# A change to a kernel

A Trainium2 kernel in raw Bass. Each change is traced through the code before it is run; then its result is given, and at the end why.

## The inputs

The reference program's inputs, by name, type and shape:

~~~text
x: float32 [32, 32, 256]
ctx_1024: float32 [32, 257, 256]
mask_1x1xSxS2_fk1: float32 [1, 1, 32, 257]
L0_xattn_Wq: float32 [256, 256]
L0_xattn_bq: float32 [256]
L0_xattn_Wk: float32 [256, 256]
L0_xattn_bk: float32 [256]
L0_xattn_Wv: float32 [256, 256]
L0_xattn_bv: float32 [256]
L0_xattn_Wo: float32 [256, 256]
L0_xattn_bo: float32 [256]
L0_attn_Wqkv: float32 [256, 768]
L0_attn_conv_w: float32 [256, 16, 4]
L0_attn_conv_b: float32 [256]
L0_attn_null_k: float32 [1, 1, 256]
L0_attn_null_v: float32 [1, 1, 256]
L0_attn_W_out: float32 [256, 256]
L0_attn_b_out: float32 [256]
L0_ffn_router_w: float32 [8, 256]
L0_ffn_w1: float32 [8, 1024, 256]
L0_ffn_b1: float32 [8, 1024]
L0_ffn_w2: float32 [8, 256, 1024]
L0_ffn_b2: float32 [8, 256]
L1_xattn_Wq: float32 [256, 256]
L1_xattn_Wk: float32 [256, 256]
L1_xattn_Wv: float32 [256, 256]
L1_xattn_Wo: float32 [256, 256]
L1_xattn_q_norm_w: float32 [16]
L1_xattn_k_norm_w: float32 [16]
L1_ffn_w_gate: float32 [256, 8]
L1_ffn_w1: float32 [8, 256, 512]
L1_ffn_w3: float32 [8, 256, 512]
L1_ffn_w2: float32 [8, 512, 256]
~~~

## The kernel

This version passes the check below. Parts that the changes do not touch are left out, as marked.

~~~python
from contextlib import ExitStack
import concourse.bass as bass
import numpy as np
from concourse import mybir
F32 = mybir.dt.float32
U32 = mybir.dt.uint32
I32 = mybir.dt.int32
ALU = mybir.AluOpType
ACT = mybir.ActivationFunctionType
AX_X = mybir.AxisListType.X
P = 128
B, T, D = 32, 32, 256
S = 257
NH, HD = 16, 16
KC = D // P
NT = B * T // P
QB = P // T
QS = QB * S
# ... lines 19 to 21 left out
TOK = B * T
# ... lines 23 to 30 left out
CF = 4
NKEY = T // CF + 1
ROOT_STEPS = 12
MASK_VALUE = -3.0e38
# ... lines 35 to 41 stand in the diff
C_TILE = C_THR + NT
C_HEAD = C_TILE + NTILE
C_OWN = C_HEAD + D
C_FIRST = C_OWN + QB * NKEY
NCONST = C_FIRST + 1
HG = 3
KQ = QB * NKEY
V_BQ, V_BK, V_BV, V_CB, V_BO, V_NK, V_NV = 0, 2, 4, 6, 8, 10, 12
NVEC = 14
def shape_constants():
    c = np.zeros((P, NCONST), np.float32)
    p = np.arange(P)
    c[:, C_IDENT:C_IDENT + P] = np.eye(P)
# ... lines 55 to 61 stand in the diff
    d = np.arange(D)
    turn = (np.outer(d, d) % D) * (2 * np.pi / D)
    cs = np.concatenate([np.cos(turn), np.sin(turn)], 1).reshape(KC, P, 2 * D)
    c[:, C_CS:C_CS + KC * 2 * D] = cs.transpose(1, 0, 2).reshape(P, -1)
    turn = (np.outer(p % T, p % T) % T) * (2 * np.pi / T)
    mine = (p[:, None] // T == p[None] // T)
    c[:, C_BD:C_BD + P] = np.cos(turn) * mine
    c[:, C_BD + P:C_BD + 2 * P] = -np.sin(turn) * mine
    q = (p % T)[:, None]
    c[:, C_KEEP:C_KEEP + P] = (p[:, None] // T == p[None] // T) & (p[:, None] <= p[None])
    def rope(pos, theta):
        freqs = np.float32(theta) ** (-np.arange(0, HD, 2, dtype=np.float32) / np.float32(HD))
        ang = pos.astype(np.float32)[:, None] * freqs[None]
        return np.concatenate([np.cos(ang), np.cos(ang), -np.sin(ang), np.sin(ang)], 1) * HD ** 0.5
    c[:, C_RQ:C_RQ + 32] = rope(p % T, 32.0)
    for m in range(KW2 + 1):
        c[:, C_RK + 32 * m:C_RK + 32 * m + 32] = rope(P * m + p if m < KW2 else 0 * p + LASTKEY, 1000.0)
    c[:, C_IOTA:C_IOTA + E_] = np.arange(E_)[None]
    c[:, C_TRI:C_TRI + P] = p[:, None] < p[None]
    c[:, C_ONES:C_ONES + P] = 1.0
    c[:, C_THR:C_THR + NT] = P * np.arange(NT)[None]
    c[:, C_TILE:C_TILE + NTILE] = np.arange(NTILE)[None]
    c[:, C_HEAD:C_HEAD + D] = (p // KQ)[:, None] == (np.arange(D) // HD % HG)[None]
    b, j = np.divmod(np.arange(KQ)[None], NKEY)
    c[:, C_OWN:C_OWN + KQ] = np.where((b != (p // T)[:, None]) | ((j >= 1) & (q < CF * (j - 1) + CF - 1)), MASK_VALUE, 0.0)
    c[:, C_FIRST] = np.where(p % T == 0, float(T), 0.0)
# ... lines 88 to 102 left out
def perceiver_block(nc, io, out):
    ctx = ExitStack()
    with ctx:
        def sb(name, shape, dt=F32):
            return ctx.enter_context(nc.sbuf_tensor(name, shape, dt))
# ... lines 108 to 111 left out
        bank = [lower[:, i, :] for i in range(4)] + [upper[:, i, :] for i in range(4)]
        const = sb("const", [P, NCONST])
        vec = sb("vec", [P, NVEC])
        ident = const[:, C_IDENT:C_IDENT + P]
# ... lines 116 to 127 left out
        wo = [sb(f"wo{l}", [P, KC, D]) for l in range(2)]
        bo_bc = sb("bo_bc", [P, D])
        negmask = sb("negmask", [P, S])
        wqkv = sb("wqkv", [P, KC, 3 * D])
        wout = sb("wout", [P, KC, D])
        cw = sb("cw", [P, KC * CF, HD])
        normw = sb("normw", [P, 2, HD])
        ropew = sb("ropew", [P, 2 * HD * (2 + KW2)])
# ... lines 136 to 143 stand in the diff
                self.at = 0
            def take(self, *shape):
                n = int(np.prod(shape))
                v = arena[:, self.at:self.at + n]
# ... lines 148 to 152 left out
                return v.rearrange(f"p ({' '.join(names)}) -> p {' '.join(names)}",
# ... lines 154 to 156 left out
        wx_loaded = [sem(f"wx{l}_loaded") for l in range(2)]
# ... lines 158 to 188 left out
        dctx = [ar.take(KC, QB, LASTKEY) for _ in range(2)]
        ktb = [ar.take(KC, S) for _ in range(2)]
        vb = [ar.take(KW2, D) for _ in range(2)]
        kraw = [[ar.take(KW2, D) for _ in range(QB)] for _ in range(2)]
# ... lines 193 to 199 left out
        kss = ar.take(QB * KW2, NH)
        kr = ar.take(QB * KW2, NH)
        lss, lr = ar.take(NH), ar.take(NH)
        assert ar.at < 21024
        probT = [ar.take(KW2, 4, P) for _ in range(2)]
        parts_of = ar.take(P)
        assert ar.at < 21536
# ... lines 207 to 212 stand in the diff
        ar.at = sums_at
        pairs = ar.take(KC, 2, T)
        merged = ar.take(KC, T)
        negmax = [xsmall[:, 4 * i:4 * i + 4] for i in range(2)]
# ... lines 217 to 223 left out
        qr = sb("qr", [P, NT * NH])
        rope_q = ropew[:, 0:32]
        KEYS_AHEAD = (2, 8)
# ... lines 227 to 232 stand in the diff
            pair = (n + c - k2) // 2 if isinstance(n, int) else it + (k + c - k2) // 2
            return n + c, k2, (j + by) % QB, pair
        def there(n):
            return not isinstance(n, int) or 0 <= n < NT
        def batch(n, j):
            return QB * n + j
# ... lines 239 to 307 left out
        def _(sp):
            sp.dma_start(x[:, :, :], io["x"].rearrange("(t p) d -> p t d", p=P)).then_inc(x_loaded, 16)
            sp.dma_start(const[:, :], io["const"]).then_inc(const_loaded, 16)
            sp.dma_start(vec[:, :], io["vec"]).then_inc(const_loaded, 16)
            def cross_weights(l):
                for dst, src in ((wq[l], "q"), (wkv[l], "kv"), (wo[l], "o")):
                    sp.dma_start(dst[:, :, :], io[f"w{l}{src}"].rearrange("(c p) n -> p c n", p=P)).then_inc(wx_loaded[l], 16)
# ... lines 315 to 318 left out
            def cross_loads(l):
                load_ctx(l, 0, 0)
                load_ctx(l, 1, 1)
                if l == 0:
# ... lines 323 to 326 left out
                    for h in range(QB):
                        sp.dma_start(negmask[T * h:T * h + T, :], io["mask"]).then_inc(mask_loaded, 16)
                    sp.dma_start(bo_bc[:, :], io["bo"]).then_inc(mask_loaded, 16)
                    sp.dma_start(wqkv[:, :, :], io["wqkv"].rearrange("(c p) n -> p c n", p=P)).then_inc(wa_loaded, 16)
# ... lines 331 to 334 left out
                with sp.Fori(1, NT // 2) as it:
                    for k in range(2):
                        sp.wait_ge(xs[l]["kw"], (2 * it + k - 1) * QB * KW2)
                        sp.wait_ge(xs[l]["dc"], (2 * it + k - 1) * QB)
                        load_ctx(l, k, 2 * it + k)
            def expert_traffic(l):
                q = ms
                base = l * NTILE
                def weights(m, k):
                    e = sp.value_load(tile_expert[0:1, bass.ds(m, 1)], min_val=0, max_val=E_ - 1)
                    sp.dma_start(ew[k][:, 0:EW[l]], io[f"ew{l}"][:, bass.ds(e * EW[l], EW[l])]).then_inc(q[f"w{k}"], 16)
                    if l == 0:
                        sp.dma_start(eb1[k], io["b1"][:, bass.ds(e * (H0 // P), H0 // P)]).then_inc(q[f"w{k}"], 16)
                def tokens(m, k):
                    sp.dma_start(exs[k], xslot[l][bass.ds(m * P, P), :]).then_inc(q[f"xs{k}"], 16)
                def store(m, k):
                    sp.wait_ge(q["dnc"], base + m + 1)
                    sp.dma_start(yslot[l][bass.ds(m * P, P), :], eys[k % 2]).then_inc(q[f"ys{k % 2}"], 16)
# ... lines 353 to 377 left out
            for l in range(2):
                sp.dma_start(xslot[l].rearrange("(t p) d -> p t d", p=P),
                             zero[:, :].unsqueeze(1).to_broadcast([P, NTILE, D])).then_inc(zeroed, 16)
# ... lines 381 to 387 left out
        def after(eng, sem, value):
            if not isinstance(value, int) or value > 0:
                eng.wait_ge(sem, value)
# ... lines 391 to 422 left out
        def _(pe):
            mm = nc.tensor.matmul
# ... lines 425 to 434 left out
            def cross(l, early=False):
                q = xs[l]
                def last_values():
                    pe.wait_ge(lastkeys_loaded, 16 * KC)
                    for m in range(KC):
                        for c in range(KC):
# ... lines 441 to 454 stand in the diff
                    ins.then_inc(q["lastkeys"], 1)
                def turn_last_keys():
                    pe.wait_ge(q["lastkeys"], 5)
# ... lines 458 to 460 left out
                def emptied_before(n, k, j, w, kind):
# ... lines 462 to 464 left out
                    if kind == "values" and there(n3):
                        pe.wait_ge(q["kc"], KW2 * batch(n3, j3) + w + 1)
                    elif kind != "turned" and l == 1 and there(n2):
                        pe.wait_ge(q["tc"], KW2 * batch(n2, j2) + w + 1)
                    elif not isinstance(b, int) or b >= 0:
# ... lines 470 to 472 left out
                def keys(n, k, j, it, w):
                    n2, k2, j2, pair = ahead(n, k, j, it, KEYS_AHEAD[l])
                    if not there(n2):
# ... lines 476 to 505 left out
                def scores(n, k, j, it):
# ... lines 507 to 519 left out
                    for i in range(4):
                        rows = slice(32 * i, 32 * i + 32)
                        for c in range(KC):
                            ins = mm(bank[i][64 * c:64 * c + 64, 0:S],
# ... lines 524 to 526 left out
                def turns(n, k, j, it, w):
                    if not there(n):
# ... lines 529 to 536 left out
                def weigh(n, k, j, it):
                    if not there(n):
                        return
                    b = batch(n, j)
# ... lines 541 to 547 stand in the diff
                        for w in range(KW2):
                            for i in range(4):
                                mm(bank[5][32 * i:32 * i + 32, 64 * c:64 * c + 64],
                                   vb[j % 2][:, w, c * P + 32 * i:c * P + 32 * i + 32], probT[j % 2][:, w, i, 64 * c:64 * c + 64],
                                   start=(w == 0), stop=(w == KW2 - 1))
                    for i in range(4):
                        part = share[j % 2][:, i, :] if l == 0 else rcp[j % 2][:, i:i + 1].to_broadcast([P, 32])
# ... lines 555 to 573 stand in the diff
                    turn_keys(n, k, j, it, 0)
                    turn_keys(n, k, j, it, 1)
                    turns(n, k, j, it, 0)
                    keys(n, k, j, it, 0)
                    turns(n, k, j, it, 1)
                    if there(n):
# ... lines 580 to 584 left out
                def slot(n, k, j, it):
# ... lines 586 to 590 left out
                    if there(n):
# ... lines 592 to 598 left out
                if l == 0:
                    pe.wait_ge(wx_loaded[l], 48)
                    for i in range(4):
# ... lines 602 to 604 left out
                        for c in range(KC):
                            ins = mm(bank[4 + i % 2][:, :], wq[0][:, c, m * P:m * P + P], xnT[:, c, h * 512:h * 512 + 512],
# ... lines 607 to 612 left out
                elif early:
                    pe.wait_ge(wx_loaded[l], 48)
# ... lines 615 to 620 left out
                else:
                    for t in range(NT):
                        pe.wait_ge(ln_copied, 4 * 3 + t // 2 + 1)
                        after(pe, q["qc"], t - 1)
                        for c in range(KC):
                            ins = mm(bank[4 + t % 2][:, 0:D], xnT[:, c, t * P:t * P + P], wq[1][:, c, :],
                                     start=(c == 0), stop=(c == KC - 1))
# ... lines 628 to 638 stand in the diff
                                ins = nc.tensor.transpose(bank[b][:, (2 * t + c) * P:(2 * t + c + 1) * P],
                                                          xn[:, 2 * b + t, c * P:c * P + P], ident)
                        ins.then_inc(q["qtw"], 1)
                    pe.wait_ge(q["qtc"], 4)
# ... lines 643 to 645 left out
            def fold_output():
# ... lines 647 to 653 left out
                for o in range(KC):
                    ins = mm(bank[7][:, 0:D], vec[:, V_BO + o:V_BO + o + 1].to_broadcast([P, P]),
                             const[:, C_CS + o * 2 * D:C_CS + o * 2 * D + D], start=(o == 0), stop=(o == KC - 1))
                ins.then_inc(q["bow"], 1)
                pe.wait_ge(q["wfc"], 1)
                for i in range(KC):
                    for o in range(KC):
                        ins = mm(bank[5 + i][:, :], woT[:, o, i * P:i * P + P],
                                 const[:, C_CS + o * 2 * D:C_CS + (o + 1) * 2 * D], start=(o == 0), stop=(o == KC - 1))
# ... lines 663 to 761 left out
            def self_gram():
# ... lines 763 to 793 left out
                def turn_back(n):
                    pe.wait_ge(q["outc"], n + 1)
# ... lines 796 to 889 left out
        def _(act):
            copy = ACT.Copy
            A = nc.scalar.activation
            def ln_root(s):
                act.wait_ge(ln_var, s + 1)
                A(ln_sd[:, :], ln_ve[:, :], ACT.Sqrt).then_inc(ln_std, 1)
            def ln_copy(s):
                for b in range(4):
                    act.wait_ge(ln_turned, 4 * TURNS[s] + b + 1)
                    A(xnT[:, :, 256 * b:256 * b + 256].rearrange("p c (t q) -> p t c q", t=2),
                      bank[b][:, :].rearrange("p (t c q) -> p t c q", t=2, c=KC), copy).then_inc(ln_copied, 1)
            def cross(l, early=False):
# ... lines 902 to 911 left out
                def keys(n, k, j, it, w):
# ... lines 913 to 917 left out
                    if l == 1:
                        after(act, q["kn"], b2 - 2 * QB + 1)
                        A(kraw[k2][j2][:, w, :], bank[6 + w][:, 0:D], copy).then_inc(q["kc"], 1)
# ... lines 921 to 924 left out
                def squares(n, k, j, it):
# ... lines 926 to 931 left out
                    A(ksq[j2 % 2], kraw[k2][j2], ACT.Square).then_inc(q["sq"], 1)
# ... lines 933 to 941 left out
                def values(n, k, j, it, w):
# ... lines 943 to 948 left out
                    A(vb[j2 % 2][:, w, :], bank[6 + w][:, 0:D], copy).then_inc(q["vc"], 1)
                def exps(n, k, j, it, half):
# ... lines 951 to 954 left out
                    act.wait_ge(q["negmax"], 2 * b2 + half + 1)
# ... lines 956 to 962 left out
                def turned(n, k, j, it):
# ... lines 964 to 968 left out
                    A(probT[j % 2][:, 0, :, :].rearrange("p i q -> p (i q)"), bank[4][:, :], copy).then_inc(q["turnc"], 1)
                def shared(n, k, j, it):
# ... lines 971 to 974 left out
                    A(parts_of, bank[5][:, P:2 * P], copy).then_inc(q["partc"], 1)
# ... lines 976 to 999 left out
                if l == 0:
                    for i in range(4):
                        m, h = divmod(i, 2)
                        act.wait_ge(q["qw"], i + 1)
                        A(qT[:, m, h * 512:h * 512 + 512], bank[4 + i % 2][:, :], ACT.Identity,
# ... lines 1005 to 1007 left out
                elif early:
                    last_values()
                    act.wait_ge(q["lastkeys"], 2)
                    A(lsq[0:B, :], lraw[0:B, :], ACT.Square).then_inc(q["lastkeys"], 1)
                    slots(act, slot, -KEYS_AHEAD[l], 1 - EARLY)
                else:
                    qsq = outT.rearrange("p c n -> p (c n)").rearrange("p (t d) -> p t d", t=NT)
                    for t in range(NT):
# ... lines 1016 to 1025 stand in the diff
                    for b in range(4):
                        act.wait_ge(q["qtw"], b + 1)
                        A(qT[:, :, 256 * b:256 * b + 256].rearrange("p c (t q) -> p t c q", t=2),
                          bank[b][:, :].rearrange("p (t c q) -> p t c q", t=2, c=KC), copy).then_inc(q["qtc"], 1)
                    slots(act, slot, -1)
            def fold_output():
                q = selfs[0]
                act.wait_ge(q["wow"], 1)
                A(woT.rearrange("p c d -> p (c d)"), bank[4][:, :], copy).then_inc(q["wfc"], 1)
                for i in range(KC):
                    act.wait_ge(q["wfw"], i + 1)
                    A(wf[:, i, :], bank[5 + i][:, :], copy).then_inc(q["wfc"], 1)
            def self_short():
                q = selfs[0]
                def projected(i):
                    m, h = ITEMS[i]
                    act.wait_ge(q["prw"], i + 1)
                    A((qT, kT, vT)[m // 2][:, m % 2, h * 512:h * 512 + 512], bank[4 + i % 2][:, :], copy).then_inc(q["prc"], 1)
                def compressed(kind, c):
# ... lines 1045 to 1047 left out
                    if kind == 0:
                        ins = A(kcT[:, c, :, 1:NKEY], raw.rearrange("p (b k) -> p b k", b=B), ACT.Identity, bias=bias)
                    else:
                        for r in range(HG):
                            ins = A(vcT[:, c, :, r, :].rearrange("p n (b k) -> p n b k", k=NKEY)[:, :, :, 1:NKEY],
                                    raw.rearrange("p (n b k) -> p n b k", b=QB, k=NKEY - 1), ACT.Identity, bias=bias)
                    ins.then_inc(q["cvc"], 1)
                def exps(n):
                    act.wait_ge(q["sub"], n + 1)
                    v = sc[n % 2][:, 0:NH, :].rearrange("p h k -> p (h k)")
                    A(v, v, ACT.Exp).then_inc(q["exp"], 1)
                def turned(n):
                    act.wait_ge(q["ptw"], n + 1)
                    after(act, q["pvw"], n - 1)
                    A(scT[n % 2].rearrange("p a q -> p (a q)")[0:KG, :],
                      upper[:, 2:4, :].rearrange("p j c -> p (j c)")[0:KG, 0:2 * HG * P], copy).then_inc(q["ptc"], 1)
                def turned_back(n):
                    act.wait_ge(q["avw"], n + 1)
                    after(act, q["aw"], n - 1)
                    A(avT[n % 2].rearrange("p c q -> p (c q)"), bank[1][:, 0:D], copy).then_inc(q["avc"], 1)
                def channels(n):
                    act.wait_ge(q["aw"], n + 1)
                    after(act, q["yw"], n - 1)
                    A(aft[n % 2], bank[2][:, :], copy).then_inc(q["ac"], 1)
# ... lines 1072 to 1089 left out
            def self_gram():
# ... lines 1091 to 1104 left out
                def weighed(n):
                    act.wait_ge(q["pvw"], n + 1)
                    after(act, q["backw"], n - 1)
                    A(gout[n % 2].rearrange("p r q -> p (r q)"), bank[2][:, :], copy).then_inc(q["outc"], 1)
# ... lines 1109 to 1117 left out
            def experts(l):
                q = ms
                base = l * NTILE
                if l == 0:
                    act.wait_ge(routed, ROUTED[l]["less_max"])
                    A(lg[:, :, :], lg[:, :, :], ACT.Exp).then_inc(gate_exp, 1)
                else:
                    act.wait_ge(routed, ROUTED[l]["less_max"])
                    A(gsm[:, 1, :], gsm[:, 0, :], ACT.Exp).then_inc(gate_exp, 1)
                def body(m, k, it, more=True):
                    if l == 0:
                        act.wait_ge(q[f"w{k}"], 32 * (it + 1))
                        for half in range(2):
                            act.wait_ge(q["upw"], 2 * m + half + 1)
# ... lines 1132 to 1136 left out
                    else:
                        after(act, q["upc"], 2 * base + m - 1)
                        act.wait_ge(q["upw"], 2 * base + 2 * m + 1)
                        A(esilu[k % 2], bank[1][:, :], ACT.Silu).then_inc(q["silu"], 1)
# ... lines 1141 to 1152 left out
        def _(dve):
# ... lines 1154 to 1159 left out
            def ln(s):
# ... lines 1161 to 1170 left out
                V.tensor_scalar(ln_ve[:, :], ln_mv[:, :, 1], 1e-5, None, ALU.add).then_inc(ln_var, 1)
                dve.wait_ge(ln_std, s + 1)
                mine(V.reciprocal(ln_rs[:, :], ln_sd[:, :]))
                for t in range(NT):
# ... lines 1175 to 1177 left out
                    V.tensor_scalar(to, of, ln_mv[:, t, 0:1], ln_rs[:, t:t + 1], ALU.subtract, ALU.mult).then_inc(ln_norm, 1)
            def finish(ins, q, t):
                ins.then_inc(x_ready if t == NT - 1 else q, 1)
            def cross(l, early=False):
                q = xs[l]
                def maxima(n, k, j, it, half):
# ... lines 1184 to 1193 left out
                    if l == 0:
# ... lines 1195 to 1199 left out
                        dve.wait_ge(q["masked"], 4 * b2 + 2 * half + 2)
                        V.tensor_scalar(negmax[p][:, two], rowmax[p][:, two], -1.0, None, ALU.mult).then_inc(q["negmax"], 1)
# ... lines 1202 to 1204 left out
                def shares(n, k, j, it):
                    if not there(n):
# ... lines 1207 to 1216 left out
                    V.tensor_tensor(share[p], const[:, C_SAME:C_SAME + 32].unsqueeze(1).to_broadcast([P, 4, 32]),
                                    rcp[p].unsqueeze(2).to_broadcast([P, 4, 32]), ALU.mult).then_inc(q["share"], 1)
                def turned(n, k, j, it):
                    if not there(n):
                        return
                    b = batch(n, j)
                    dve.wait_ge(q["turnw"], KW2 * b + 2)
                    after(dve, q["pvw"], b - 1)
                    V.tensor_copy(probT[j % 2][:, 1, :, :].rearrange("p i q -> p (i q)"), bank[4][:, :]).then_inc(q["turnc"], 1)
# ... lines 1226 to 1238 stand in the diff
                    V.tensor_tensor(merged, pairs[:, :, 0, :], pairs[:, :, 1, :], ALU.add).then_inc(q["merge"], 1)
# ... lines 1240 to 1245 stand in the diff
                    ins = V.tensor_tensor(xv, xv, bank[5][:, 0:D], ALU.add)
                    if isinstance(n, int) and n == NT - 1:
                        ins.then_inc(x_ready, 1)
                        return
                    ins.then_inc(q["xa"], 1)
                    dve.wait_ge(q["xa"], n + 1)
                    V.bn_stats(ln_stats.rearrange("p t s -> p (t s)")[:, bass.ds(n * 6, 6)],
                               x.rearrange("p t d -> p (t d)")[:, bass.ds(n * D, D)])
                def sums(n, k, j, it):
                    n2, k2, j2, pair = ahead(n, k, j, it, SUMS_AHEAD)
                    if not there(n2):
# ... lines 1257 to 1261 left out
                    V.tensor_reduce(kss[:, KW2 * j2:KW2 * j2 + KW2, :].rearrange("p w h -> p (w h)"),
                                    ksq[j2 % 2].rearrange("p w (h d) -> p (w h) d", d=HD), AX_X, ALU.add).then_inc(q["ss"], 1)
                    if j2 < QB - 1:
                        return
                    dve.wait_ge(q["ss"], b2 + 1)
                    after(dve, q["kn"], QB * n2)
# ... lines 1268 to 1272 left out
                    inv_root(flat(kr), flat(kss), QB * KW2 * NH, rooted)
                def norm(n, k, j, it):
                    n2, k2, j2, pair = ahead(n, k, j, it, NORM_AHEAD)
                    if not there(n2):
# ... lines 1277 to 1280 left out
                    V.tensor_tensor(kn[j2 % 2].rearrange("p w (h d) -> p (w h) d", d=HD),
                                    kraw[k2][j2].rearrange("p w (h d) -> p (w h) d", d=HD),
                                    kr[:, KW2 * j2:KW2 * j2 + KW2, :].rearrange("p w h -> p (w h)").unsqueeze(2)
                                    .to_broadcast([P, KW2 * NH, HD]), ALU.mult).then_inc(q["kn"], 1)
                def inv_root(dst, src, w, step, r=P):
# ... lines 1286 to 1288 left out
                    step(V.tensor_scalar(v, src, 1e-6 * HD, None, ALU.add))
                    step(V.tensor_scalar(yi, v.bitcast(I32), 1, None, ALU.logical_shift_right))
                    step(V.tensor_scalar(yi, yi, -1.0, float(0x5f3759df - 2 ** 31), ALU.mult, ALU.add))
                    for i in range(3):
                        step(V.scalar_tensor_tensor(t, v, 0.5, y, ALU.mult, ALU.mult))
                        step(V.tensor_tensor(t, t, y, ALU.mult))
                        step(V.scalar_tensor_tensor(dst if i == 2 else y, t, 1.5, y, ALU.subtract, ALU.mult))
# ... lines 1296 to 1307 stand in the diff
                def slot(n, k, j, it):
                    if l == 1:
                        second_slot(n, k, j, it)
                        return
                    n0, k0, j0, _ = ahead(n, k, j, it, -1)
# ... lines 1313 to 1319 stand in the diff
                    turned(n, k, j, it)
                if l == 0:
                    dve.wait_ge(mask_loaded, 16 * (QB + 1))
                    mine(V.tensor_scalar(negmask[:, :], negmask[:, :], -1e9, None, ALU.mult))
                    for t in range(NT):
                        ins = V.tensor_tensor(x[:, t, :], x[:, t, :], bo_bc[:, :], ALU.add)
                    mine(ins)
                    slots(dve, slot, -KEYS_AHEAD[l])
                elif early:
# ... lines 1329 to 1331 left out
                    mine(V.tensor_reduce(lss[0:B, :], lsq[0:B, :].rearrange("p (h d) -> p h d", d=HD), AX_X, ALU.add))
                    inv_root(lr[0:B, :], lss[0:B, :], NH, mine, B)
                    V.tensor_tensor(lsq[0:B, :].rearrange("p (h d) -> p h d", d=HD), lraw[0:B, :].rearrange("p (h d) -> p h d", d=HD),
                                    lr[0:B, :].unsqueeze(2).to_broadcast([B, NH, HD]), ALU.mult).then_inc(q["lastkeys"], 1)
                    slots(dve, slot, -KEYS_AHEAD[l], 1 - EARLY)
                    return
                else:
# ... lines 1339 to 1342 left out
                    bc = lambda v, n: v.unsqueeze(1).to_broadcast([P, NT * NH, n])
                    dve.wait_ge(q["qc"], NT)
                    mine(V.tensor_reduce(qss[:, :], h3(q1), AX_X, ALU.add))
                    inv_root(qr[:, :], qss[:, :], NT * NH, mine)
                    mine(V.tensor_tensor(h3(q0), h3(q0), qr[:, :].unsqueeze(2).to_broadcast([P, NT * NH, HD]), ALU.mult))
                    dve.wait_ge(q["rw"], 1)
                    V.tensor_tensor(h3(q1), h3(q0), bc(rope_q[:, 0:HD], HD), ALU.mult)
                    V.tensor_tensor(h3(q2)[:, :, 0:8], h3(q0)[:, :, 8:16], bc(rope_q[:, HD:HD + 8], 8), ALU.mult)
                    mine(V.tensor_tensor(h3(q2)[:, :, 8:16], h3(q0)[:, :, 0:8], bc(rope_q[:, HD + 8:2 * HD], 8), ALU.mult))
# ... lines 1352 to 1357 stand in the diff
                heads = lambda n: sc[n % 2][:, 0:NH, :]
                def values(n):
                    dve.wait_ge(q["vrw"], n + 1)
                    after(dve, q["pvw"], n - 1)
                    V.tensor_tensor(vbd[n % 2][0:KG, :], bank[0][0:KG, 0:D], const[0:KG, C_HEAD:C_HEAD + D], ALU.mult)\
                     .then_inc(q["vbd"], 1)
                def scores(n):
                    dve.wait_ge(q["sw"], n + 1)
                    after(dve, q["ptw"], n - 1)
                    V.tensor_tensor(heads(n).rearrange("p (c h) k -> p c h k", c=KC),
                                    upper[:, 0:KC, 0:8 * KQ].rearrange("p c (h k) -> p c h k", k=KQ),
                                    const[:, C_OWN:C_OWN + KQ].unsqueeze(1).unsqueeze(1).to_broadcast([P, KC, 8, KQ]), ALU.add)\
# ... lines 1370 to 1372 left out
                    V.tensor_tensor(heads(n), heads(n), smx[:, :].unsqueeze(2).to_broadcast([P, NH, KQ]), ALU.subtract)\
                     .then_inc(q["sub"], 1)
                def sums(n):
                    dve.wait_ge(q["exp"], n + 1)
                    mine(V.tensor_reduce(ssum[:, :], heads(n), AX_X, ALU.add))
                    mine(V.reciprocal(srcp[:, :], ssum[:, :]))
                def norm(n):
                    dve.wait_ge(q["pvw"], n + 1)
                    after(dve, q["avw"], n - 1)
                    V.tensor_tensor(av[n % 2], bank[0][:, D:2 * D].rearrange("p (h d) -> p h d", d=HD),
                                    srcp[:, :].unsqueeze(2).to_broadcast([P, NH, HD]), ALU.mult).then_inc(q["normed"], 1)
# ... lines 1384 to 1391 left out
                V.scalar_tensor_tensor(x[:, :, :], bank[7][:, 0:D].unsqueeze(1).to_broadcast([P, NT, D]),
                                       const[:, C_FIRST:C_FIRST + 1], x[:, :, :], ALU.mult, ALU.add).then_inc(q["bias"], 1)
                dve.wait_ge(q["bias"], 1)
                for i in range(4):
# ... lines 1396 to 1398 left out
                    V.tensor_copy(first, vec[:, (V_NK, V_NV)[kind] + c:(V_NK, V_NV)[kind] + c + 1].unsqueeze(1)
                                  .to_broadcast([P, first.shape[1], 1])).then_inc(q["null"], 1)
# ... lines 1401 to 1413 left out
            def self_gram():
# ... lines 1415 to 1434 left out
                for n in range(NT):
                    for g in (0, 2):
                        dve.wait_ge(q["exp"], 4 * n + g + 1)
                        v = gram[g][n % 2]
                        V.tensor_tensor(v, v, keep.unsqueeze(1).to_broadcast([P, GH, P]), ALU.mult).then_inc(q["keptv"], 1)
# ... lines 1440 to 1444 left out
            def experts(l, s):
# ... lines 1446 to 1487 left out
                V.tensor_tensor(chosen[:, :], flat(onehot[0]), flat(onehot[1]), ALU.add).then_inc(routed, 1)
                if l == 0:
                    V.tensor_tensor(gate[:, :, :], onehot[0][:, :, :], b3(gsm[:, 2, :]), ALU.mult)
                    mine(V.tensor_tensor(lg[:, :, :], onehot[1][:, :, :], b3(gsm[:, 3, :]), ALU.mult))
                    V.tensor_tensor(gate[:, :, :], gate[:, :, :], lg[:, :, :], ALU.add).then_inc(routed, 1)
# ... lines 1493 to 1515 left out
                if l == 0:
# ... lines 1517 to 1519 left out
                    for t in range(NT):
                        dve.wait_ge(q["cwb"], t + 1)
                        V.tensor_tensor(x[:, t, :], x[:, t, :], bank[4 + t % 2][:, 0:D], ALU.add).then_inc(q["cwbc"], 1)
# ... lines 1523 to 1525 left out
                def prod(m, k):
                    if l == 1:
                        dve.wait_ge(q["silu"], m + 1)
                        dve.wait_ge(q["upw"], 2 * base + 2 * m + 2)
                        V.tensor_tensor(eh[k % 2][:, 0:nh, :].rearrange("p c q -> p (c q)"), bank[2][:, :], esilu[k % 2],
                                        ALU.mult).then_inc(q["upc"], 1)
# ... lines 1532 to 1566 left out
        def _(pool):
            G = nc.gpsimd
            own = Tally(pool_own)
            def cross(l):
                q = xs[l]
                def rope(dst, src, r, first, m, sem_name, base):
# ... lines 1573 to 1576 left out
                    G.tensor_tensor(turned[:, :, :, 0:8], of[:, :, :, 8:16], bc(HD, HD + 8), ALU.mult).then_inc(q["turned"], 1)
                    G.tensor_tensor(turned[:, :, :, 8:16], of[:, :, :, 0:8], bc(HD + 8, 2 * HD), ALU.mult).then_inc(q["turned"], 1)
                    G.tensor_tensor(straight, of, bc(0, HD), ALU.mult).then_inc(q["turned"], 1)
                    pool.wait_ge(q["turned"], 3 * base + 3)
                    G.tensor_tensor(dst, ka[0:r, 0:m, :], kb[0:r, 0:m, :], ALU.add).then_inc(q[sem_name], 1)
# ... lines 1582 to 1590 left out
                def last_column(n, k, j, it):
# ... lines 1592 to 1596 left out
                    G.tensor_copy(ktb[j2 % 2][:, :, LASTKEY:S], klast[:, :, bass.ds(b2, 1)]).then_inc(q["kl"], 1)
                def differ(n, k, j, it):
# ... lines 1599 to 1605 left out
                    G.tensor_tensor(dctx[k2][:, :, j2, :], of[:, :, 0:LASTKEY],
                                    of[:, :, LASTKEY:S].to_broadcast([P, KC, LASTKEY]), ALU.subtract).then_inc(q["dc"], 1)
                def spread(n, k, c):
                    after(pool, q["scores"], QB * (n - 1))
                    G.tensor_tensor(xq[k][:, c, :, :, :],
                                    qT[:, c, bass.ds(n * P, P)].rearrange("p (j q) -> p j q", j=QB).unsqueeze(2)
                                    .to_broadcast([P, QB, 2, T]),
                                    const[:, C_PAIR:C_PAIR + 2].unsqueeze(1).unsqueeze(3).to_broadcast([P, QB, 2, T]),
                                    ALU.mult).then_inc(q["qbd"], 1)
                def slot(n, k, j, it):
# ... lines 1616 to 1618 left out
                    if there(n) and there(n + 1) and j < KC:
# ... lines 1620 to 1625 left out
                else:
                    pool.wait_ge(normw_loaded, 16)
                    for base, m_, dst in ((C_RQ, 1, 0), (C_RK, KW2 + 1, 32)):
                        which = 0 if base == C_RQ else 1
                        tab = const[:, base:base + 32 * m_].rearrange("p (m k) -> p m k", k=32)
                        o = ropew[:, dst:dst + 32 * m_].rearrange("p (m k) -> p m k", k=32)
                        for a, b, wa in ((0, 16, 0), (16, 24, 8), (24, 32, 0)):
                            wv = normw[:, which, wa:wa + b - a].unsqueeze(1).to_broadcast([P, m_, b - a])
                            ins = G.tensor_tensor(o[:, :, a:b], tab[:, :, a:b], wv, ALU.mult)
# ... lines 1635 to 1645 stand in the diff
                    slots(pool, slot, -KEYS_AHEAD[l], -TURN_AHEAD)
                    pool.wait_ge(q["lastkeys"], 7)
                    slots(pool, slot, -TURN_AHEAD, 0)
                    pool.wait_ge(q["qtc"], 4)
# ... lines 1650 to 1652 left out
            def self_short():
                q = selfs[0]
                pool.wait_ge(x_ready, 1)
                for v in sc:
                    own.inc(G.memset(v[:, NH:, :], 0.0))
                pool.wait_ge(pool_own, own.n)
                G.memset(mark[:, :], 0.0).then_inc(blanked, 1)
                pool.wait_ge(wa_loaded, 48)
                G.tensor_tensor(bdw.rearrange("p a (h o) -> p a h o", o=HD),
                                cw[:, :, :].unsqueeze(2).to_broadcast([P, KC * CF, 8, HD]),
                                const[:, C_HM1:C_HM1 + 8].unsqueeze(1).unsqueeze(3).to_broadcast([P, KC * CF, 8, HD]),
                                ALU.mult).then_inc(q["bdw"], 1)
                pool.wait_ge(q["cvc"], 2)
                pool.wait_ge(q["null"], 2)
                for n in range(NT):
                    after(pool, q["sw"], n - 1)
                    for c in range(KC):
                        mine = kcT[:, c, QB * n:QB * n + QB, :].rearrange("p b k -> p (b k)")
                        G.tensor_tensor(kbd[n % 2][:, c, :, :], mine.unsqueeze(1).to_broadcast([P, 8, KQ]),
                                        const[:, C_HM16:C_HM16 + 8].unsqueeze(2).to_broadcast([P, 8, KQ]), ALU.mult)\
                            .then_inc(q["kbd"], 1)
            def self_gram():
# ... lines 1675 to 1679 left out
                G.memset(mark[:, :], 0.0).then_inc(q["pads"], 1)
                for n in range(NT):
                    for g in (1, 3):
                        pool.wait_ge(q["exp"], 4 * n + g + 1)
                        v = gram[g][n % 2]
                        G.tensor_tensor(v, v, keep.unsqueeze(1).to_broadcast([P, GH, P]), ALU.mult).then_inc(q["keptg"], 1)
# ... lines 1686 to 1745 left out
~~~

## The check

Each version is built for the chip and then run in the instruction-level simulator with its race detector on. The run must end, and the outputs must be finite and agree with the reference within bounds. A version can fail by a data race, a semaphore race, a deadlock, NaN or inf, wrong values, a read of memory that it has not written, or a refusal by the build. The simulator fills memory that was never written with NaN and refuses most reads of bytes that still belong to an earlier tile.

## Change 1, to the kernel above

~~~diff
--- before.py
+++ after.py
@@ -35,7 +35,7 @@
 GH = NH // 4
 PAD = 2 * HD
 C_IDENT, C_SAME, C_PAIR, C_HM1, C_HM16 = 0, 128, 160, 162, 170
-C_CS, C_BD, C_KEEP, C_TOKB, C_EVEN, C_RQ, C_RK = 178, 1202, 1458, 1586, 1714, 1716, 1748
+C_CS, C_BD, C_KEEP, C_EVEN, C_RQ, C_RK = 178, 1202, 1458, 1586, 1588, 1620
 C_IOTA = C_RK + 32 * (KW2 + 1)
 C_TRI, C_ONES = C_IOTA + E_, C_IOTA + E_ + P
 C_THR = C_ONES + P
@@ -55,7 +55,6 @@
     c[:, C_SAME:C_SAME + 32] = (p[:, None] // T % 2 == np.arange(32)[None] // HD)
     c[:, C_PAIR:C_PAIR + 2] = (p[:, None] // HD % 2 == np.arange(2)[None]) * HD ** -0.5
     c[:, C_EVEN:C_EVEN + 2] = (p[:, None] // HD % 2 == np.arange(2)[None])
-    c[:, C_TOKB:C_TOKB + P] = p[:, None] == np.arange(P)[None] // T
     same = (p[:, None] // HD == np.arange(8)[None])
     c[:, C_HM1:C_HM1 + 8] = same
     c[:, C_HM16:C_HM16 + 8] = same * D ** -0.5
@@ -136,8 +135,6 @@
         ctxl = sb("ctxl", [P, KC, B])
         vlast = [sb(f"vlast{l}", [P, KC, B]) for l in range(2)]
         klast = sb("klast", [P, KC, B])
-        vwo = sb("vwo", [QB, NT, D])
-        wo_pair = wqkv[:, :, 0:2 * D].rearrange("p c (e d) -> p c e d", e=2)
         arena = sb("arena", [P, 26000])
         class Arena:
             def __init__(self):
@@ -207,6 +204,9 @@
         ar.at = 21536
         xq = [ar.take(KC, QB, 2, T) for _ in range(2)]
         attended = [ar.take(KC, 2, P) for _ in range(2)]
+        both = attended[0]
+        joined, second = [v.rearrange("p c e q -> p (c e q)")[:, i:i + KC * P].rearrange("p (c q) -> p c q", c=KC)
+                          for v, i in ((attended[1], 0), (attended[1], KC * P))]
         prob = [ar.take(4, S) for _ in range(2)]
         share = [ar.take(4, 32) for _ in range(2)]
         xsmall = ar.take(64)
@@ -227,6 +227,7 @@
         DIFF_AHEAD = (2, 7)
         SUMS_AHEAD, NORM_AHEAD, ROPE_AHEAD, TURN_AHEAD = 7, 3, 3, 2
         EARLY = 3
+        OUT_SLOT = (1, 2)
         def ahead(n, k, j, it, by):
             c = (j + by) // QB
             k2 = (k + c) % 2
@@ -441,14 +442,6 @@
                             ins = mm(bank[6][:, m * B:m * B + B], wkv[l][:, c, D + m * P:D + m * P + P], ctxl[:, c, :],
                                      start=(c == 0), stop=(c == KC - 1))
                     ins.then_inc(q["lvw"], 1)
-                def last_outputs():
-                    for b in range(4):
-                        for t in range(2):
-                            n = 2 * b + t
-                            for c in range(KC):
-                                ins = mm(bank[b][0:QB, t * D:t * D + D], vlast[l][:, c, QB * n:QB * n + QB], wo[l][:, c, :],
-                                         start=(c == 0), stop=(c == KC - 1))
-                        ins.then_inc(q["vww"], 1)
                 def last_keys():
                     for c in range(KC):
                         ins = mm(bank[7][0:B, 0:D], ctxl[:, c, :], wkv[l][:, c, 0:D], start=(c == 0), stop=(c == KC - 1))
@@ -541,7 +534,7 @@
                     pe.wait_ge(q["vc"], KW2 * b + KW2)
                     pe.wait_ge(q["share" if l == 0 else "recip"], b + 1)
                     after(pe, q["outc"], b)
-                    if j == 1:
+                    if j == OUT_SLOT[l]:
                         after(pe, q["xa"], n)
                     pe.wait_ge(q["turnc"], KW2 * b + 2)
                     for c in range(KC):
@@ -555,19 +548,21 @@
                         ins = mm(bank[5][32 * i:32 * i + 32, P:2 * P], part, ident, start=True, stop=True)
                     ins.then_inc(q["pvw"], 1)
                 def project(n, k, j):
-                    if j != 1 or (isinstance(n, int) and n == 0):
+                    if j != OUT_SLOT[l] or (isinstance(n, int) and n == 0):
                         return
                     output(n - 1, k ^ 1)
                 def output(n, k):
+                    if l == 1:
+                        pe.wait_ge(q["joined"], n + 1)
+                        if not isinstance(n, int) or n + 1 < NT:
+                            pe.wait_ge(q["outc"], QB * n + QB + 2)
+                        for c in range(KC):
+                            ins = mm(bank[5][:, 0:D], joined[:, c, :], wo[l][:, c, :], start=(c == 0), stop=(c == KC - 1))
+                        ins.then_inc(q["ow"], 1)
+                        return
                     pe.wait_ge(q["outc"], QB * n + QB + (1 if not isinstance(n, int) or n + 1 < NT else 0))
                     for c in range(KC):
-                        for e in range(2 if l == 1 else 0):
-                            mm(bank[5][:, 0:D], attended[k][:, c, e, :], wo_pair[:, c, e, :], start=(c == 0 and e == 0), stop=False)
-                        if l == 0:
-                            ins = mm(bank[5][:, 0:D], attended[k][:, c, 0, :], wo[0][:, c, :], start=(c == 0), stop=(c == KC - 1))
-                    if l == 1:
-                        ins = mm(bank[5][:, 0:D], const[0:QB, C_TOKB:C_TOKB + P],
-                                 vwo.rearrange("j n d -> j (n d)")[:, bass.ds(n * D, D)], start=False, stop=True)
+                        ins = mm(bank[5][:, 0:D], attended[k][:, c, 0, :], wo[0][:, c, :], start=(c == 0), stop=(c == KC - 1))
                     ins.then_inc(q["ow"], 1)
                 def second_slot(n, k, j, it):
                     scores(n, k, j, it)
@@ -628,11 +623,8 @@
                         ins.then_inc(q["qw"], 1)
                     pe.wait_ge(q["qc"], NT)
                     turn_last_keys()
-                    last_outputs()
                     slots(pe, slot, 1 - EARLY, -1)
-                    pe.wait_ge(q["wop"], KC)
                     pe.wait_ge(q["qrope"], 1)
-                    pe.wait_ge(q["vwc"], 4)
                     for b in range(4):
                         for t in range(2):
                             for c in range(KC):
@@ -1016,10 +1008,6 @@
                         act.wait_ge(q["qw"], t + 1)
                         A(qsq[:, t, :], bank[4 + t % 2][:, 0:D], ACT.Square)
                         A(xn[:, t, :], bank[4 + t % 2][:, 0:D], copy).then_inc(q["qc"], 1)
-                    for b in range(4):
-                        act.wait_ge(q["vww"], b + 1)
-                        A(vwo[:, 2 * b:2 * b + 2, :], bank[b][0:QB, :].rearrange("j (n d) -> j n d", d=D), copy)\
-                            .then_inc(q["vwc"], 1)
                     act.wait_ge(q["lastkeys"], 6)
                     A(klast[:, :, :], bank[5][:, 0:KC * B].rearrange("p (c b) -> p c b", c=KC), copy).then_inc(q["lastkeys"], 1)
                     slots(act, slot, 1 - EARLY, -1)
@@ -1226,13 +1214,15 @@
                 def merge(n, k, j):
                     b = batch(n, j)
                     dve.wait_ge(q["partc"], b + 1)
+                    if l == 1:
+                        if j == 0:
+                            after(dve, q["joined"], n)
+                        V.tensor_tensor(both[:, :, :, T * j:T * j + T],
+                                        bank[5][:, 0:P].rearrange("p (c e q) -> p c e q", c=KC, e=2),
+                                        parts_of.rearrange("p (c e q) -> p c e q", c=KC, e=2), ALU.mult).then_inc(q["outc"], 1)
+                        return
                     if j == 0:
                         after(dve, q["ow"], n - 1)
-                    if l == 1:
-                        V.tensor_tensor(attended[k][:, :, :, T * j:T * j + T],
-                                        bank[5][:, 0:P].rearrange("p (c e q) -> p c e q", c=KC, e=2),
-                                        parts_of.rearrange("p (c e q) -> p c e q", c=KC, e=2), ALU.mult).then_inc(q["outc"], 1)
-                        return
                     V.tensor_tensor(pairs.rearrange("p c e q -> p (c e q)"), bank[5][:, 0:P], parts_of, ALU.mult)\
                      .then_inc(q["merge"], 1)
                     dve.wait_ge(q["merge"], 2 * b + 1)
@@ -1240,6 +1230,17 @@
                     dve.wait_ge(q["merge"], 2 * b + 2)
                     V.tensor_tensor(attended[k][:, :, 0, T * j:T * j + T], merged,
                                     vlast[l][:, :, bass.ds(b, 1)].to_broadcast([P, KC, T]), ALU.add).then_inc(q["outc"], 1)
+                def join(n):
+                    dve.wait_ge(q["outc"], QB * n + QB)
+                    after(dve, q["ow"], n)
+                    for c in range(KC):
+                        V.scalar_tensor_tensor(second[:, c, :].rearrange("p (j q) -> p j q", j=QB),
+                                               both[:, c, 1, :].rearrange("p (j q) -> p j q", j=QB), const[:, C_EVEN + 1:C_EVEN + 2],
+                                               vlast[l][:, c, bass.ds(n * QB, QB)].unsqueeze(2).to_broadcast([P, QB, T]),
+                                               ALU.mult, ALU.add).then_inc(q["half"], 1)
+                    dve.wait_ge(q["half"], KC * n + KC)
+                    V.scalar_tensor_tensor(joined, both[:, :, 0, :], const[:, C_EVEN:C_EVEN + 1], second, ALU.mult, ALU.add)\
+                     .then_inc(q["joined"], 1)
                 def added(n):
                     dve.wait_ge(q["ow"], n + 1)
                     xv = x.rearrange("p t d -> p (t d)")[:, bass.ds(n * D, D)]
@@ -1296,12 +1297,14 @@
                 def second_slot(n, k, j, it):
                     n0, k0, j0, _ = ahead(n, k, j, it, -1)
                     norm(n, k, j, it)
+                    if j == 1 and there(n) and not (isinstance(n, int) and n == 0):
+                        join(n - 1)
                     if there(n0):
                         merge(n0, k0, j0)
                     maxima(n, k, j, it, 0)
                     shares(n, k, j, it)
                     maxima(n, k, j, it, 1)
-                    if j == 1 and there(n) and not (isinstance(n, int) and n == 0):
+                    if j == OUT_SLOT[l] and there(n) and not (isinstance(n, int) and n == 0):
                         added(n - 1)
                     turned(n, k, j, it)
                     sums(n, k, j, it)
@@ -1313,7 +1316,7 @@
                     if there(n0):
                         merge(n0, k0, j0)
                     shares(n, k, j, it)
-                    if j == 1 and there(n) and not (isinstance(n, int) and n == 0):
+                    if j == OUT_SLOT[l] and there(n) and not (isinstance(n, int) and n == 0):
                         added(n - 1)
                     maxima(n, k, j, it, 0)
                     maxima(n, k, j, it, 1)
@@ -1352,6 +1355,8 @@
                     V.tensor_tensor(q0, q1, q2, ALU.add).then_inc(q["qrope"], 1)
                     slots(dve, slot, 1 - EARLY)
                 merge(NT - 1, 1, QB - 1)
+                if l == 1:
+                    join(NT - 1)
                 added(NT - 1)
             def self_short():
                 q = selfs[0]
@@ -1635,11 +1640,6 @@
                             own.inc(ins)
                     pool.wait_ge(pool_own, own.n)
                     G.memset(mark[:, :], 0.0).then_inc(q["rw"], 1)
-                    pool.wait_ge(wx_loaded[1], 48)
-                    for c in range(KC):
-                        G.tensor_tensor(wo_pair[:, c, :, :], wo[1][:, c, :].unsqueeze(1).to_broadcast([P, 2, D]),
-                                        const[:, C_EVEN:C_EVEN + 2].unsqueeze(2).to_broadcast([P, 2, D]), ALU.mult)\
-                         .then_inc(q["wop"], 1)
                     pool.wait_ge(q["lastkeys"], 4)
                     rope(lraw[0:B, :].unsqueeze(1), lsq[0:B, :].unsqueeze(1), B, KW2, 1, "lastkeys", 0)
                     pool.wait_ge(q["lastkeys"], 5)
~~~

### Trace

1. Hunks in order.
- Constants: `C_TOKB` goes, `C_EVEN`, `C_RQ`, `C_RK` become 1586, 1588, 1620; its fill goes.
- Buffers: `vwo` and the alias `wo_pair` over `wqkv` go; `both` is `attended[0]`, `joined` and `second` are halves of `attended[1]`.
- `OUT_SLOT = (1, 2)` is new.
- PE: `last_outputs` goes; `weigh` and `project` use `OUT_SLOT`; `output` for layer 1 reads `joined` and `wo[1]` into bank 5; waits on `wop` and `vwc` go.
- ACT: the `vww` wait and `vwo` copies go.
- DVE: layer 1 `merge` writes `both`; `join` is new, with `half` and `joined`; calls are added in slot j=1 and the tail; `added` moves to j=2.
- Pool: the `wo_pair` build and its `wx_loaded[1]` wait go.

2. Constant offsets. `C_KEEP` is 1458 and 128 wide, ending at 1586. `C_EVEN` takes 1586..1587. `C_RQ` takes 1588..1619, and `C_RK` starts at 1620. Everything after derives from `C_RK`, and `NCONST` follows. No overlap or hole results.

3. New views. `ar.take(KC, 2, P)` holds 512 floats. The flat slices are 0:256 and 256:512, each viewed as `c q` with 2 by 128. They are disjoint, and `both` lies in the other allocation. `attended[1]` was first written in layer 1 by merge(1,0), in slot (1,1); now join(0) writes it in the same slot, immediately earlier. The layer 0 reader, output(7), was already awaited by that layer's `added(NT - 1)`. No earlier lifetime is opened.

4. Is the algebra kept? The old sum was the even half times even rows of `wo`, the odd half times odd rows, plus `vlast` times the whole of `wo`. New: `second = both[:, c, 1] * C_EVEN[1] + vlast`, then `joined = both[:, :, 0] * C_EVEN[0] + second`. An even-head row gives both0 + vlast, an odd-head row gives both1 + vlast. Contracted with `wo[1]`, this is the same product. The token column is T*j+q; `vlast[l][:, c, bass.ds(n * QB, QB)]` is broadcast over T as `[P, QB, T]`, so token T*j+q gets batch 4n+j. Correct. Wrong-parity rows are finite, since `weigh` fills all 128 partitions and columns 0:P of bank 5 through i, c, and masking them gives 0.

5. Operand rules. Both operations in `join` have SBUF inputs starting at partition 0, a `[P, 1]` SBUF scalar, and fp32 data. The different-quadrant hazard of the Trainium skill's VectorE page does not arise. The matmul has `joined[:, c, :]` [128,128] stationary and `wo[1][:, c, :]` [128,256] moving, giving 256 fp32 columns, inside one bank.

6. DVE order, first trips. Slots (0,1), (0,2), (0,3) run merge(0,0..2), slot (1,0) runs merge(0,3), and `outc` reaches 4. Slot (1,1): join(0) waits `outc >= 4`; `ow >= 0` is skipped. Two `half` increments give 2, and the wait is KC*0+2 = 2. Then `joined` is 1. Next merge(1,0) waits `joined >= 1` before it overwrites `both[..., 0:32]`. The same-engine read-after-write pairs are held by `outc` and `half`; the write over `both` is held by `joined`.

7. PE in slot (1,2). output(0) waits `joined >= 1` and `outc >= 0+4+2 = 6`. Does 6 arrive without PE's help? merge(1,1) runs in DVE slot (1,2), before `added(0)`, needing `partc >= 6` from weigh(1,1), which was issued in PE slot (1,1). So 6 is reached. That merge also proves that ACT's read of bank 5 columns P:2P and DVE's read of columns 0:P are complete, so output may overwrite 0:256. Was the threshold moved with the slot? It was +1 for j=1 and is +2 for j=2; they agree.

8. After output(0), `ow` is 1; added(0) waits `ow >= 1`, reads bank 5 and makes `xa` 1. weigh(1,2) waits `xa >= 1` under `if j == OUT_SLOT[l]`. This keeps PE out of the bank during the DVE read. The call order of project and weigh is in left-out lines; the former j=1 arrangement needs project first in the same way, and the diff leaves that order alone.

9. Middle trip, n=5. Slot (5,1): join(4) waits `outc >= 20`, supplied by merge(4,3) in slot (5,0), and `ow >= 4`, supplied by output(3) in slot (4,2), already awaited by added(3). `half` goes to 10 against a wait of 10. PE in slot (5,2) waits `joined >= 5` and `outc >= 22`; merge(5,1) gives 22. join(5) in slot (6,1) waits `ow >= 5`, so PE has finished reading `joined` before it is rewritten. `second` is read only on DVE, by an operation whose `joined` increment merge(5,0) awaited.

10. Last trip. Output(6) in slot (7,2) waits `outc >= 30`, reached by merge(7,1), also when n is a register expression. At the end merge(7,3) gives 32, join(7) waits 32 and `ow >= 7`, then `half` 16 and `joined` 8. The final PE call to `output` is in left-out lines; with integer n=7 it skips the `outc` wait and needs `joined >= 8`, which follows merge(7,3). added(7) raises `x_ready`. Join comes before added on DVE, so there is no cycle.

11. Is `vlast[1]` ordered for its new reader, DVE? ACT calls `last_values()` in the early phase, before the `lastkeys` Square. join waits `outc`, whose merges waited `partc`, an increment on a much later ACT copy. The Trainium skill's TensorE page calls ACT strict FIFO, so the earlier write is behind that chain. The writing lines themselves are left out.

12. Removed waits. The `vwc` wait kept PE's transposes into banks 0..3 behind ACT's reads of `last_outputs`; those reads are gone. Earlier readers of these banks, the `ln_copied` copies, are awaited to 4*3+3+1 = 16 at t=7. The `wop` wait guarded only `wo_pair`; PE now reads `wo[1]`, and its early branch has `pe.wait_ge(wx_loaded[l], 48)`. Pool's remaining steps read `lsq` and write `lraw` under `lastkeys >= 4`, with no need for the weights. ACT's klast copy keeps its wait for 6.

13. Semaphore names. `half` and `joined` are new in `xs[1]`, while the table's construction lies in left-out lines. The diff also drops `vww`, `vwc`, `wop` without editing a list, which fits names made on use; this cannot be confirmed from print. Each new semaphore has one incrementing engine, DVE, and exact cumulative waits.

14. Weighing. No ordering or arithmetic fault is found. The riskiest access is output(n-1) overwriting bank 5 in slot j=2, closed by `pe.wait_ge(q["outc"], QB * n + QB + 2)`; next is the single-buffered `both`, closed by `after(dve, q["joined"], n)`. The remaining doubt is in unseen lines: the semaphore table and the PE slot order. The forecast is a pass.

Verdict before the run: it passes the check (chance of passing: 88 in 100).

### Result

The version passed the check. It also gave the right result on a Trainium2 chip.

## Why change 1 passed

A near version failed with a data race:

~~~text
RaceCondition: Single-core race (core 0)
WRITE(arena) without proper synchronization with prior op READ(arena) which is DVE instruction #1019, but this WRITE is only synchronized with DVE instructions through #1018.
[cut]
~~~

From that version to this one:

~~~diff
--- before.py
+++ after.py
@@ -1216,4 +1216,6 @@
                     dve.wait_ge(q["partc"], b + 1)
                     if l == 1:
+                        if j == 0:
+                            after(dve, q["joined"], n)
                         V.tensor_tensor(both[:, :, :, T * j:T * j + T],
                                         bank[5][:, 0:P].rearrange("p (c e q) -> p c e q", c=KC, e=2),
~~~

The place most easily broken is the reuse of `both`. Layer 1 used to alternate `attended[k]`; now every tile's merges write the single `attended[0]`, while `join(n - 1)` still reads it. In slot j=1, `join(n - 1)` is issued on DVE just before the merge that writes batch j=0 of tile n, columns 0:32. Issue order on one engine does not make that safe for the race detector. The line that orders it is `after(dve, q["joined"], n)` under `if j == 0:`. For n=1 it waits for `joined` >= 1, the increment of join(0)'s last operation.

The near version lacks exactly those two added lines. Its message names a WRITE of `arena` against a prior READ by DVE instruction #1019, ordered only through #1018. Likely #1019 is the final `scalar_tensor_tensor` of `join`, which reads `both[:, :, 0, :]`. #1018 is likely the second `half` operation, which the wait `dve.wait_ge(q["half"], KC * n + KC)` already covers. The writer is then likely the merge. The rule comes from the message: on DVE, a write needs proper synchronization with a prior read of the same bytes, even one by DVE itself. The Trainium skill's VectorE page measures same-engine read-after-write.

The trace in hindsight. The forecast was right. Step 6 decided it: it names the reader, the writer and the `joined` >= 1 wait, and step 14 lists the single-buffered `both` with the same line, though only second after bank 5. Recounted: `outc` 6, 22 and 30, `half` 2, 10 and 16, and `ln_copied` 16 all hold. Steps 8, 10, 11 and 13 rested partly on left-out lines: the PE slot order, the final PE `output`, the write of `vlast`, and the semaphore table. The pass settles these for the check, and the chip run gave the right result.

To carry over. When a change replaces alternating buffers by one buffer that a new operation reads, check that the next tile's first write waits on the increment of the last operation reading it, even when both run on the same Vector engine.
